# A change to a kernel

A Trainium2 kernel in Tile. Each change is traced through the code before it is run; then its result is given, and at the end why.

## The inputs

The reference program's inputs, by name, type and shape:

~~~text
x: float32 [16, 1024, 256]
adj: int32 [16, 1024, 1024]
L0_gnn_W: float32 [4, 256, 64]
L0_gnn_a_src: float32 [4, 5, 64]
L0_gnn_a_dst: float32 [4, 5, 64]
L0_gnn_bias: float32 [4, 64]
L0_gnn_ln_gamma: float32 [4, 64]
L0_gnn_ln_beta: float32 [4, 64]
L1_gnn_gamma1: float32 [256]
L1_gnn_beta1: float32 [256]
L1_gnn_gamma2: float32 [256]
L1_gnn_beta2: float32 [256]
L1_gnn_W1: float32 [256, 1024]
L1_gnn_b1: float32 [1024]
L1_gnn_W2: float32 [1024, 256]
L1_gnn_b2: float32 [256]
~~~

## The kernel

This version passes the check below. Parts that the changes do not touch are left out, as marked.

~~~python
import math
from contextlib import ExitStack
import concourse.bass as bass
import concourse.tile as tile
from concourse import mybir
from concourse._compat import with_exitstack
from concourse.masks import make_identity
F32 = mybir.dt.float32
BF16 = mybir.dt.bfloat16
I32 = mybir.dt.int32
U8 = mybir.dt.uint8
AF = mybir.ActivationFunctionType
OP = mybir.AluOpType
PSUM = bass.MemoryType.PSUM
P = 128
NEG0 = -1e9
NEG1 = -1e30
EPS_HEAD = 1e-6
EPS = 1e-5
LOW = 1e-30
HIGH = 1e20
@with_exitstack
# ... lines 23 to 43 left out
):
    nc = tc.nc
    B, N, D = x.shape
    H0, _, HO = w0.shape
    T = a_src.shape[2]
    DFF = w1.shape[1]
    H1 = 8
    HD = D // H1
    NB = N // P
    DC = D // P
    FC = DFF // P
    HALF = 512
    NH = N // HALF
    BPH = HALF // P
    Q = 32
    PAIR = 2
    GB = 2
    QUAD = 4
    WAIT0 = 10.0
    WAIT1 = 4
    SCALE1 = 1.0 / math.sqrt(HD)
    assert H0 * HO == D and PAIR * HO == P and H0 * Q == P and DC * P == D and NB * P == N
    const = ctx.enter_context(tc.tile_pool(name="const", bufs=1))
    one = ctx.enter_context(tc.tile_pool(name="one", bufs=1))
    two = ctx.enter_context(tc.tile_pool(name="two", bufs=2))
    three = ctx.enter_context(tc.tile_pool(name="three", bufs=3))
    six = ctx.enter_context(tc.tile_pool(name="six", bufs=6))
    small = ctx.enter_context(tc.tile_pool(name="small", bufs=4))
    ps_s = ctx.enter_context(tc.tile_pool(name="ps_s", bufs=4, space=PSUM))
    ps_a = ctx.enter_context(tc.tile_pool(name="ps_a", bufs=2, space=PSUM))
    ps_o = ctx.enter_context(tc.tile_pool(name="ps_o", bufs=2, space=PSUM))
    ident = const.tile([P, P], F32, name="ident")
    make_identity(nc, ident)
    identb = const.tile([P, P], BF16, name="identb")
    nc.vector.tensor_copy(identb, ident)
    spread = const.tile([P, P], F32, name="spread")
# ... lines 80 to 82 left out
    unit = const.tile([P, H1 // QUAD, Q], F32, name="unit")
# ... lines 84 to 86 left out
    mhalf = const.tile([P, BPH * H0], F32, name="mhalf")
    nc.vector.memset(mhalf, -0.5)
    NR = NB * (H1 + 2 * H0)
    okr = const.tile([P, NR], F32, name="okr")
    nc.vector.memset(okr, 1.0)
    types = const.tile([P, B * NB], F32, name="types")
    w0e = const.tile([P, DC, D + H0], F32, name="w0e")
# ... lines 94 to 96 left out
    wsrc = const.tile([P, DC, P], F32, name="wsrc")
    nc.vector.memset(wsrc, 0.0)
    for src, dst in ((a_src, wsrc.rearrange("p c (h q) -> p c h q", q=Q)[:, :, :, 0]), (a_dst, w0e[:, :, D : D + H0])):
        a = one.tile([P, H0, HO, T], F32, name="h")
# ... lines 101 to 104 left out
        for c in range(DC):
            t = two.tile([P, H0, HO], F32, name="z")
            nc.vector.tensor_mul(t, w0e[:, c, 0:D].rearrange("p (h e) -> p h e", e=HO), a[:, :, :, 0])
            nc.vector.tensor_reduce(dst[:, c, :], t, axis=mybir.AxisListType.X, op=OP.add)
    def rows(src, name):
        t = const.tile([P, D], F32, name=name)
        nc.scalar.dma_start(t, bass.AP(tensor=src.tensor, offset=src.offset, ap=[[0, P], [1, D]]))
        return t
    columns = []
    for name, src in (("g1_c", gamma1), ("be1_c", beta1), ("g2_c", gamma2), ("be2_c", beta2)):
        t = const.tile([P, DC], F32, name=name)
        nc.scalar.dma_start(t, src.rearrange("(c p) -> p c", p=P))
        columns.append(t)
    bias0_r = rows(bias0, "bias0_r")
    lng0_r = rows(lng0, "lng0_r")
    lnb0_r = rows(lnb0, "lnb0_r")
    g1_r = rows(gamma1, "g1_r")
    be1_r = rows(beta1, "be1_r")
    b2_r = rows(b2, "b2_r")
    nc.vector.tensor_sub(b2_r, b2_r, be1_r)
    w1_sb = const.tile([P, DC, DFF], F32, name="w1_sb")
    nc.scalar.dma_start(w1_sb, w1.rearrange("(c p) f -> p c f", p=P))
    w2_sb = const.tile([P, FC, D], F32, name="w2_sb")
    nc.scalar.dma_start(w2_sb, w2.rearrange("(c p) d -> p c d", p=P))
    b1_sb = const.tile([P, FC], F32, name="b1_sb")
    nc.scalar.dma_start(b1_sb, b1.rearrange("c p -> p c"))
    g1_c, be1_c, g2_c, be2_c = columns
    pb = ps_o.tile([P, FC], F32, name="po")
# ... lines 133 to 140 left out
    def power(src, n, name):
        r = small.tile([P, n], F32, name=name)
        nc.gpsimd.tensor_tensor(r, src, mhalf[:, :n], op=OP.pow)
        return r
    def statistics(src, mv):
        st = small.tile([P, 6], F32, name="st")
        nc.vector.bn_stats(st, src)
        nc.vector.bn_aggr(mv, st)
    def normalise(dst, src):
        mv = small.tile([P, 2], F32, name="mv")
        statistics(src, mv)
        v = small.tile([P, 1], F32, name="v")
        nc.vector.tensor_scalar(v, mv[:, 1:2], EPS, None, op0=OP.add)
        r = power(v, 1, "r")
        nc.vector.tensor_scalar(dst, src, mv[:, 0:1], r, op0=OP.subtract, op1=OP.mult)
    def transpose_rows(dst, src, scale=None, shift=None):
        pt = ps_s.tile([P, DC, GB, P], F32, name="ps")
        for g in range(GB):
            for c in range(DC):
                nc.tensor.transpose(pt[:, c, g, :], src[:, g, c * P : (c + 1) * P], ident)
        pt = pt.rearrange("p c g q -> p c (g q)")
        if scale is None:
            nc.scalar.copy(dst, pt)
        else:
            for c in range(DC):
                nc.scalar.activation(
                    dst[:, c, :], pt[:, c, :], AF.Identity, bias=shift[:, c : c + 1], scale=scale[:, c : c + 1]
                )
    def load_x(t, b, k, count):
        nc.sync.dma_start(t, x[b, k * P : (k + count) * P, :].rearrange("(g p) d -> p g d", p=P))
    adj_blocks = {}
    def load_adj(i):
        b, k = divmod(i, NB)
        if b < B:
            ak = adj_blocks[i] = two.tile([P, N], BF16, name="ak")
            nc.gpsimd.dma_start(ak, adj[b, k * P : (k + 1) * P, :])
    def prepare(b, h, esr):
        for k in range(0, NB, GB):
            xk = two.tile([P, GB, D], F32, name="xk")
            load_x(xk, b, k, GB)
            xT = two.tile([P, DC, GB * P], F32, name="xT")
            transpose_rows(xT, xk)
            yield 1.0
            es = ps_s.tile([P, GB * P], F32, name="ps")
            for c in range(DC):
                nc.tensor.matmul(es, wsrc[:, c, :], xT[:, c, :], start=c == 0, stop=c == DC - 1)
            nc.scalar.copy(esr[:, k * P : (k + GB) * P], es)
            for g in range(GB):
                ph = ps_s.tile([P, D + H0], F32, name="ps")
                for c in range(DC):
                    nc.tensor.matmul(ph, xT[:, c, g * P : (g + 1) * P], w0e[:, c, :], start=c == 0, stop=c == DC - 1)
                nc.vector.tensor_copy(h[:, k + g, :], ph)
            yield 2.7
    def masks(b, mask):
        for k in range(NB):
            i = b * NB + k
            ak = adj_blocks.pop(i)
            pt = ps_s.tile([P, NB, P], BF16, name="ps")
            for j in range(NB):
                nc.tensor.transpose(pt[:, j, :], ak[:, j * P : (j + 1) * P], identb)
            nc.vector.tensor_copy(mask[k // BPH][:, :, k % BPH * P : (k % BPH + 1) * P], pt)
            nc.scalar.activation(ak, ak, AF.Square, bias=mhalf[:, 0:1], accum_out=types[:, i : i + 1])
            load_adj(i + 2)
            yield 1.0
    def values0(h, factors, dinv, v0):
        ed = h[:, :, D : D + H0]
        nc.scalar.activation(factors, ed, AF.Exp)
        nc.scalar.activation(dinv, ed, AF.Exp, scale=-0.99)
        for k in range(NB):
            v = v0[:, k].rearrange("p h e -> p (h e)")
            nc.gpsimd.tensor_add(v, h[:, k, 0:D], bias0_r)
            nc.gpsimd.tensor_mul(v0[:, k], v0[:, k], factors[:, k, :, None].to_broadcast([P, H0, HO]))
    def attention0(b, h, v0, esr, dinv, factors, mask, rinv, x1, v1, nT, later):
        groups = [(n, pair) for n in range(NH) for pair in range(H0 // PAIR)]
        steps = [(n, pair, j2) for n, pair in groups for j2 in range(0, NB, 2)]
        def spread_factor(n, pair):
            cb = two.tile([P, PAIR, HALF], F32, name="cb")
            pbs = [ps_s.tile([P, HALF], F32, name="ps") for _ in range(PAIR)]
            for e in range(PAIR):
                q = slice((pair * PAIR + e) * Q, (pair * PAIR + e + 1) * Q)
                nc.tensor.matmul(pbs[e], spread[q, :], esr[q, n * HALF : (n + 1) * HALF], start=True, stop=True)
            for e in range(PAIR):
                nc.scalar.activation(cb[:, e, :], pbs[e], AF.Exp, scale=0.99)
            return cb
        def weights(cb, n, pair, j2):
            ps = []
            for jb in (j2, j2 + 1):
                p = three.tile([P, PAIR, HALF], F32, name="p0")
                for e in range(PAIR):
                    hd = pair * PAIR + e
                    nc.vector.scalar_tensor_tensor(
                        p[:, e, :], cb[:, e, :], dinv[:, jb, hd : hd + 1], mask[n][:, jb, :], op0=OP.max, op1=OP.mult
                    )
                ps.append(p)
            return ps
        def products(ps, pair, j2, av, sums):
            for i, p in enumerate(ps):
                for e in range(PAIR):
                    for q in range(HO // Q):
                        at = e * HO + q * Q
                        nc.tensor.matmul(
                            av[at : at + Q, :],
                            v0[:, j2 + i, pair * PAIR + e, q * Q : (q + 1) * Q],
                            p[:, e, :],
                            start=j2 + i == 0,
                            stop=j2 + i == NB - 1,
                        )
            for e in range(PAIR):
                for i, p in enumerate(ps):
                    at = e * HO + i * Q
                    hd = pair * PAIR + e
                    nc.tensor.matmul(
                        sums[at : at + Q, :],
                        factors[:, j2 + i, hd : hd + 1].to_broadcast([P, Q]),
                        p[:, e, :],
                        start=j2 == 0,
                        stop=j2 == NB - 2,
                    )
        cbs = {groups[0]: spread_factor(*groups[0])}
        yield 1.0
        ps = weights(cbs[groups[0]], *steps[0])
        yield 0.5
        for i, (n, pair, j2) in enumerate(steps):
            if j2 == 0:
                av = ps_a.tile([P, HALF], F32, name="acc")
                sums = ps_a.tile([P, HALF], F32, name="acc")
# ... lines 267 to 274 left out
            if j2 == NB - 2:
                if pair == 0:
                    oT = one.tile([P, H0 // PAIR, HALF], F32, name="oT0")
                nc.scalar.copy(oT[:, pair, :], av)
                sT = one.tile([P, HALF], F32, name="sT")
                nc.vector.tensor_copy(sT, sums)
                later.append([1, totals(n, pair, sT, rinv)])
                if pair == H0 // PAIR - 1:
                    later.append([2, after0(b, n, oT, rinv, h, x1[n], v1[n], nT[n])])
    def totals(n, pair, sT, rinv):
        pt = ps_s.tile([P, BPH, P], F32, name="ps")
        for q in range(BPH):
            nc.tensor.transpose(pt[:, q, :], sT[:, q * P : (q + 1) * P], ident)
        parts = pt.rearrange("p k (e i z) -> p k e i z", e=PAIR, z=Q)
        total = small.tile([P, BPH, PAIR], F32, name="total")
        nc.vector.tensor_copy(total, parts[:, :, :, 0, 0])
        nc.vector.tensor_add(total, total, parts[:, :, :, 1, 0])
        nc.vector.reciprocal(rinv[:, n * BPH : (n + 1) * BPH, pair * PAIR : (pair + 1) * PAIR], total)
        yield 0
    def after0(b, n, oT, rinv, h, x1, v1, nT):
        blocks = slice(n * BPH, (n + 1) * BPH)
        heads = [P, BPH * H0, HO]
        rowwise = [P, BPH, D]
        xl = one.tile(rowwise, F32, name="xl")
        load_x(xl, b, n * BPH, BPH)
        nc.gpsimd.tensor_add(xl, xl, lnb0_r[:, None, :].to_broadcast(rowwise))
        o = two.tile(rowwise, F32, name="o0")
        oh = o.rearrange("p g (h e) -> p (g h) e", e=HO)
        for q in range(0, BPH, GB):
            pt = ps_s.tile([P, GB, D], F32, name="ps")
            for g in range(GB):
                for pair in range(H0 // PAIR):
                    nc.tensor.transpose(
                        pt[:, g, pair * P : (pair + 1) * P], oT[:, pair, (q + g) * P : (q + g + 1) * P], ident
                    )
            nc.vector.tensor_mul(
                o[:, q : q + GB, :].rearrange("p g (h e) -> p (g h) e", e=HO),
                pt.rearrange("p g (h e) -> p (g h) e", e=HO),
                rinv[:, n * BPH + q : n * BPH + q + GB, :]
                .rearrange("p g h -> p (g h)")[:, :, None]
                .to_broadcast([P, GB * H0, HO]),
            )
        nc.vector.scalar_tensor_tensor(o, o, 0.0, h[:, blocks, 0:D], op0=OP.max, op1=OP.add)
        s = small.tile([P, BPH * H0], F32, name="s0")
        nc.vector.tensor_reduce(s, oh, axis=mybir.AxisListType.X, op=OP.add)
        nc.vector.scalar_tensor_tensor(
            oh, s[:, :, None].to_broadcast(heads), -1.0 / HO, oh, op0=OP.mult, op1=OP.add
        )
        sq = one.tile(rowwise, F32, name="oT0")
        nc.scalar.activation(sq, o, AF.Square)
        v = small.tile([P, BPH * H0], F32, name="v0s")
        nc.vector.tensor_reduce(v, sq.rearrange("p g (h e) -> p (g h) e", e=HO), axis=mybir.AxisListType.X, op=OP.add)
        nc.vector.tensor_scalar(v, v, 1.0 / HO, EPS_HEAD, op0=OP.mult, op1=OP.add)
        nc.gpsimd.tensor_mul(o, o, lng0_r[:, None, :].to_broadcast(rowwise))
        r = power(v, BPH * H0, "r0")
        nc.vector.tensor_mul(oh, oh, r[:, :, None].to_broadcast(heads))
        nc.vector.tensor_add(o, o, xl)
        mv = small.tile([P, BPH, 2], F32, name="mv0")
        for g in range(BPH):
            statistics(o[:, g, :], mv[:, g, :])
        v2 = small.tile([P, 2, BPH], F32, name="v2")
        nc.vector.tensor_scalar(v2[:, 0, :], mv[:, :, 1], 1.0 + EPS, EPS * EPS, op0=OP.mult, op1=OP.add)
        nc.vector.tensor_scalar(v2[:, 1, :], mv[:, :, 1], EPS, None, op0=OP.add)
        r2 = power(v2.rearrange("p i g -> p (i g)"), 2 * BPH, "r2")
        for i, dst in enumerate((v1, x1)):
            for g in range(BPH):
                nc.vector.tensor_scalar(
                    dst[:, g, :],
                    o[:, g, :],
                    mv[:, g, 0:1],
                    r2[:, i * BPH + g : i * BPH + g + 1],
                    op0=OP.subtract,
                    op1=OP.mult,
                )
        nc.gpsimd.tensor_add(x1, x1, be1_r[:, None, :].to_broadcast(rowwise))
        yield WAIT0
        for g in range(0, BPH, GB):
            transpose_rows(nT[:, :, g * P : (g + GB) * P], v1[:, g : g + GB, :], g1_c, be1_c)
            yield 0
    def attention1(nT, v1, mask, done):
        def weights(n, quad, jb):
            keys = slice(jb % BPH * P, (jb % BPH + 1) * P)
            tiles = [ps_s.tile([P, HALF], F32, name="ps") for _ in range(QUAD)]
# ... lines 358 to 361 left out
            for e in range(0, QUAD, PAIR):
                p = six.tile([P, PAIR, HALF], F32, name="p")
# ... lines 364 to 367 left out
            return ps
        def products(n, quad, jb, ps, av, sums):
            for e in range(QUAD):
                hd = quad * QUAD + e
                nc.tensor.matmul(
                    av[e * Q : (e + 1) * Q, :],
                    v1[jb // BPH][:, jb % BPH, hd * HD : (hd + 1) * HD],
                    ps[e // PAIR][:, e % PAIR, :],
                    start=jb == 0,
                    stop=jb == NB - 1,
                )
            for e in range(QUAD):
                nc.tensor.matmul(
                    sums[e * Q : (e + 1) * Q, :],
                    unit[:, quad, :],
                    ps[e // PAIR][:, e % PAIR, :],
                    start=quad == 0 and jb == 0,
                    stop=quad == H1 // QUAD - 1 and jb == NB - 1,
                )
        steps = [(n, quad, jb) for n in range(NH) for quad in range(H1 // QUAD) for jb in range(NB)]
        LAG = 2
        ready = {}
        for i in range(len(steps) + LAG):
# ... lines 391 to 395 left out
            if jb == 0:
                av = ps_o.tile([P, HALF], F32, name="po")
                if quad == 0:
                    sums = ps_o.tile([P, HALF], F32, name="po")
                    oT = one.tile([P, H1 // QUAD + 1, HALF], F32, name="oT1")
            products(n, quad, jb, ready.pop(i - LAG), av, sums)
            yield 3.0
            if jb == NB - 1:
                nc.vector.tensor_copy(oT[:, quad, :], av)
                if quad == H1 // QUAD - 1:
                    nc.vector.tensor_copy(oT[:, H1 // QUAD, :], sums)
                    done(n, oT)
    def finish1(n, oT, x1, rinv, yT):
        rowwise = [P, BPH, D]
        pt = ps_s.tile([P, BPH, P], F32, name="ps")
        for q in range(BPH):
            nc.tensor.transpose(pt[:, q, :], oT[:, H1 // QUAD, q * P : (q + 1) * P], ident)
        nc.vector.reciprocal(
            rinv[:, n * BPH : (n + 1) * BPH, :].rearrange("p k (g e) -> p k g e", e=QUAD),
            pt.rearrange("p k (e z) -> p k z e", z=Q)[:, :, 0 : H1 // QUAD, :],
        )
        yield
        o = two.tile(rowwise, F32, name="o0")
        for q in range(0, BPH, GB):
            pt = ps_s.tile([P, GB, D], F32, name="ps")
            for g in range(GB):
                for quad in range(H1 // QUAD):
                    nc.tensor.transpose(
                        pt[:, g, quad * P : (quad + 1) * P], oT[:, quad, (q + g) * P : (q + g + 1) * P], ident
                    )
            nc.vector.tensor_mul(
                o[:, q : q + GB, :].rearrange("p g (h e) -> p (g h) e", e=HD),
                pt.rearrange("p g (h e) -> p (g h) e", e=HD),
                rinv[:, n * BPH + q : n * BPH + q + GB, :]
                .rearrange("p g h -> p (g h)")[:, :, None]
                .to_broadcast([P, GB * H1, HD]),
            )
        nc.gpsimd.tensor_mul(o, o, g1_r[:, None, :].to_broadcast(rowwise))
        nc.gpsimd.tensor_add(o, o, x1)
        mv = small.tile([P, BPH, 2], F32, name="mv1")
        for g in range(BPH):
            statistics(o[:, g, :], mv[:, g, :])
        v = small.tile([P, BPH], F32, name="v1s")
        nc.vector.tensor_scalar(v, mv[:, :, 1], EPS, None, op0=OP.add)
        r = power(v, BPH, "r1")
        nc.gpsimd.tensor_add(x1, x1, b2_r[:, None, :].to_broadcast(rowwise))
        nc.gpsimd.tensor_add(x1, x1, o)
        for g in range(BPH):
            nc.vector.tensor_scalar(o[:, g, :], o[:, g, :], mv[:, g, 0:1], r[:, g : g + 1], op0=OP.subtract, op1=OP.mult)
        for _ in range(WAIT1):
            yield
        for g in range(0, BPH, GB):
            transpose_rows(yT[:, :, g * P : (g + GB) * P], o[:, g : g + GB, :])
            yield
    def in_range(values):
        for op, bound in ((OP.max, LOW), (OP.min, HIGH)):
            seen = small.tile([P, NR], F32, name="seen")
            nc.vector.scalar_tensor_tensor(seen, values, bound, values, op0=op, op1=OP.is_equal)
            nc.vector.tensor_tensor(okr, okr, seen, op=OP.min)
    def mlp(b, n, yT, x1):
        for q in range(0, BPH, GB):
            hid = []
            for f in range(FC):
                if f % 4 == 0:
                    hid.append(three.tile([P, 4, GB * P], F32, name="hid"))
                ph = ps_s.tile([P, GB * P], F32, name="ps")
# ... lines 462 to 472 left out
            for g in range(GB):
                k = n * BPH + q + g
                po = ps_o.tile([P, D], F32, name="po")
# ... lines 476 to 483 left out
                z = two.tile([P, D], F32, name="z")
                nc.vector.tensor_add(z, po, x1[:, q + g, :])
                normalise(z, z)
                nc.sync.dma_start(out[b, k * P : (k + 1) * P, :], z)
                yield 3.5
    handed = {}
    def layer0():
        later = []
        def between(main):
            for cost in main:
                yield cost
                for item in list(later):
                    item[0] -= cost
                    if item[0] <= 0:
                        wait = next(item[1], None)
                        if wait is None:
                            later.remove(item)
                        else:
                            item[0] = wait
                            yield 1.0
        for b in range(B):
            seen = two.tile([P, NR], F32, name="ranges")
            rinv1 = seen[:, 0 : NB * H1].rearrange("p (k h) -> p k h", h=H1)
            rinv0 = seen[:, NB * H1 : NB * (H1 + H0)].rearrange("p (k h) -> p k h", h=H0)
            factors = seen[:, NB * (H1 + H0) : NR].rearrange("p (k h) -> p k h", h=H0)
            h = one.tile([P, NB, D + H0], F32, name="h")
            esr = one.tile([P, N], F32, name="esr")
            yield from between(prepare(b, h, esr))
            dinv = two.tile([P, NB, H0], F32, name="dinv")
            v0 = one.tile([P, NB, H0, HO], F32, name="v0")
            values0(h, factors, dinv, v0)
            mask = [two.tile([P, NB, HALF], U8, name=f"mask{n}") for n in range(NH)]
            yield from between(masks(b, mask))
            x1 = [three.tile([P, BPH, D], F32, name="x1") for _ in range(NH)]
            v1 = [three.tile([P, BPH, D], F32, name="v1") for _ in range(NH)]
            nT = [three.tile([P, DC, HALF], F32, name="nT") for _ in range(NH)]
            handed[b] = seen, rinv1, mask, x1, v1, nT
            yield from between(attention0(b, h, v0, esr, dinv, factors, mask, rinv0, x1, v1, nT, later))
        yield from between(1.0 for _ in range(3 * int(WAIT0)))
    def layer1():
        for b in range(B):
            seen, rinv1, mask, x1, v1, nT = handed.pop(b)
            late = []
            def between(main):
                for cost in main:
                    yield cost
                    if late and next(late[0], late) is late:
                        late.pop(0)
            yT = [two.tile([P, DC, HALF], F32, name="yT") for _ in range(NH)]
            yield from between(
                attention1(nT, v1, mask, lambda n, oT: late.append(finish1(n, oT, x1[n], rinv1, yT[n])))
            )
            yield from between(mlp(b, 0, yT[0], x1[0]))
            while late:
                for _ in late.pop(0):
                    yield 0.0
            in_range(seen)
            yield from mlp(b, 1, yT[1], x1[1])
    WORK0 = NB // GB * 3.7 + NB * 1.0 + 1.5 + NB * H0 // 2 * 2.7 + 10.0
    WORK1 = 3.0 * (NH * NB * H1 // QUAD) + NB * (1.75 * FC // 4 + 3.5)
    AHEAD = 1.2
    load_adj(0)
    load_adj(1)
# ... lines 547 to 562 left out
    right = const.tile([P, B * NB], F32, name="right")
    nc.vector.tensor_scalar(right, types, N / 4, None, op0=OP.is_equal)
    nc.vector.tensor_reduce(ok, right, axis=mybir.AxisListType.X, op=OP.min)
    least = const.tile([P, 1], F32, name="least_r")
# ... lines 567 to 589 left out
):
    nc = tc.nc
    B, N, D = x.shape
    H0, _, HO = w0.shape
    T = a_src.shape[2]
    DFF = w1.shape[1]
    H1 = 8
    HD = D // H1
    NB = N // P
    DC = D // P
    FC = DFF // P
    HALF = 512
    NH = N // HALF
    BPH = HALF // P
    R = H0 * T
    G = 32
    SCALE1 = 1.0 / math.sqrt(HD)
    assert H0 * HO == D and R <= G and DC * P == D and NB * P == N
    const = ctx.enter_context(tc.tile_pool(name="const", bufs=1))
    one = ctx.enter_context(tc.tile_pool(name="one", bufs=1))
    two = ctx.enter_context(tc.tile_pool(name="two", bufs=2))
    three = ctx.enter_context(tc.tile_pool(name="three", bufs=3))
    small = ctx.enter_context(tc.tile_pool(name="small", bufs=4))
    ps_s = ctx.enter_context(tc.tile_pool(name="ps_s", bufs=2, space=PSUM))
    ps_t = ctx.enter_context(tc.tile_pool(name="ps_t", bufs=2, space=PSUM))
    ps_o = ctx.enter_context(tc.tile_pool(name="ps_o", bufs=2, space=PSUM))
    ident = const.tile([P, P], F32, name="ident")
    make_identity(nc, ident)
    sel = const.tile([3 * G, R], BF16, name="sel")
# ... lines 619 to 621 left out
    mhalf = const.tile([P, H0], F32, name="mhalf")
    nc.vector.memset(mhalf, -0.5)
    w0_sb = const.tile([P, DC, H0, HO], F32, name="w0_sb")
# ... lines 625 to 628 left out
    for name, src in (("asrc", a_src), ("adst", a_dst)):
        a = const.tile([P, DC, 3 * G], F32, name=name)
# ... lines 631 to 637 left out
    def rows(src, name):
        t = const.tile([P, D], F32, name=name)
        nc.scalar.dma_start(t, bass.AP(tensor=src.tensor, offset=src.offset, ap=[[0, P], [1, D]]))
        return t
    bias0_r = rows(bias0, "bias0_r")
    lng0_r = rows(lng0, "lng0_r")
    lnb0_r = rows(lnb0, "lnb0_r")
    g1_r = rows(gamma1, "g1_r")
    be1_r = rows(beta1, "be1_r")
    g2_r = rows(gamma2, "g2_r")
    be2_r = rows(beta2, "be2_r")
    b2_r = rows(b2, "b2_r")
    w1_sb = const.tile([P, DC, DFF], F32, name="w1_sb")
    nc.scalar.dma_start(w1_sb, w1.rearrange("(c p) f -> p c f", p=P))
    w2_sb = const.tile([P, FC, D], F32, name="w2_sb")
    nc.scalar.dma_start(w2_sb, w2.rearrange("(c p) d -> p c d", p=P))
    b1_sb = const.tile([P, FC], F32, name="b1_sb")
    nc.scalar.dma_start(b1_sb, b1.rearrange("c p -> p c"))
    def rstd(var, eps, n):
        v = small.tile([P, n], F32, name=f"v{n}")
        nc.vector.tensor_scalar(v, var, eps, None, op0=OP.add)
        r = small.tile([P, n], F32, name=f"r{n}")
        nc.gpsimd.tensor_tensor(r, v, mhalf[:, :n], op=OP.pow)
        return r
    def normalise(dst, src):
        st = small.tile([P, 6], F32, name="st")
        nc.vector.bn_stats(st, src)
        mv = small.tile([P, 2], F32, name="mv")
        nc.vector.bn_aggr(mv, st)
        r = rstd(mv[:, 1:2], EPS, 1)
        nc.vector.tensor_scalar(dst, src, mv[:, 0:1], r, op0=OP.subtract, op1=OP.mult)
    def norm_affine(dst, src, g, b):
        t = two.tile([P, D], F32, name="na")
        normalise(t, src)
        nc.gpsimd.tensor_mul(t, t, g)
        nc.gpsimd.tensor_add(dst, t, b)
    def transpose_rows(dst, src, k):
        pt = ps_t.tile([P, BPH, P], F32, name="pt")
        for c in range(DC):
            nc.tensor.transpose(pt[:, c, :], src[:, k, c * P : (c + 1) * P], ident)
        nc.scalar.copy(dst[:, :, k * P : (k + 1) * P], pt[:, :DC, :])
    def prepare(xb):
        xT = two.tile([P, DC, N], F32, name="fT")
        for k in range(NB):
            transpose_rows(xT, xb, k)
        h = one.tile([P, NB, D], F32, name="h")
        for k in range(NB):
            ph = ps_o.tile([P, D], F32, name="po")
            for c in range(DC):
                nc.tensor.matmul(ph, xT[:, c, k * P : (k + 1) * P], w0f[:, c, :], start=c == 0, stop=c == DC - 1)
            nc.vector.tensor_copy(h[:, k, :], ph)
        hT = one.tile([P, DC, N], F32, name="big")
        for m in range(DC):
            ph = ps_s.tile([P, N], F32, name="ps")
            for n in range(NH):
                cols = slice(n * HALF, (n + 1) * HALF)
                for c in range(DC):
                    nc.tensor.matmul(
                        ph[:, cols], w0f[:, c, m * P : (m + 1) * P], xT[:, c, cols], start=c == 0, stop=c == DC - 1
                    )
            nc.scalar.copy(hT[:, m, :], ph)
        parts = []
        for name, a in zip(("es3", "ed3"), avec):
            pe = ps_s.tile([P, N], F32, name="ps")
            for n in range(NH):
                cols = slice(n * HALF, (n + 1) * HALF)
                for c in range(DC):
                    nc.tensor.matmul(pe[: 3 * G, cols], a[:, c, :], hT[:, c, cols], start=c == 0, stop=c == DC - 1)
            e3 = two.tile([3 * G, N], BF16, name=name)
            rest = one.tile([3 * G, N], F32, name="rest")
            nc.scalar.copy(e3, pe[: 3 * G, :])
            for g in (1, 2):
                s = slice(g * G, (g + 1) * G)
                nc.vector.tensor_sub(rest[s], pe[s, :], e3[s])
                nc.vector.tensor_copy(e3[s], rest[s])
            s = slice(2 * G, 3 * G)
            nc.vector.tensor_sub(rest[s], rest[s], e3[s])
            nc.vector.tensor_copy(e3[s], rest[s])
            parts.append(e3)
        return h, parts[0], parts[1]
    def masks(b, k, neg1):
        ak = two.tile([P, N], I32, name="ak")
        nc.sync.dma_start(ak, adj[b, k * P : (k + 1) * P, :])
        mt = two.tile([P, T, N], U8, name="mt")
        for t in range(T):
            nc.gpsimd.tensor_scalar(mt[:, t, :], ak, float(t + 1), None, op0=OP.is_equal)
        neg0 = two.tile([P, N], F32, name="neg0")
        nc.gpsimd.tensor_scalar(neg0, ak, 0.0, NEG0, op0=OP.is_equal, op1=OP.mult)
        nc.gpsimd.tensor_scalar(neg1[:, k, :], ak, 0.0, NEG1, op0=OP.is_le, op1=OP.mult)
        return mt, neg0
    def logits0(k, hd, es3, ed3, mt, neg0, sums):
        w = two.tile([P, N], F32, name="w")
        for t in range(T):
            yield
            r = hd * T + t
            e = ps_s.tile([P, N], F32, name="ps")
# ... lines 734 to 749 left out
        p = three.tile([P, N], F32, name="p")
        nc.vector.scalar_tensor_tensor(p, w, 0.01, w, op0=OP.mult, op1=OP.max)
        mx = small.tile([P, 1], F32, name="mx")
        nc.vector.tensor_tensor_reduce(p, p, neg0, 1.0, -3e38, OP.add, OP.max, mx)
        nmx = small.tile([P, 1], F32, name="nmx")
        nc.vector.tensor_scalar(nmx, mx, -1.0, None, op0=OP.mult)
        nc.scalar.activation(p, p, AF.Exp, bias=nmx, scale=1.0, accum_out=sums[:, hd : hd + 1])
        return p
    def after0(k, av, sums, xb, h, x1, nrm):
        rinv = small.tile([P, H0], F32, name="rinv0")
        nc.vector.reciprocal(rinv, sums)
        o = two.tile([P, H0, HO], F32, name="o")
        nc.vector.tensor_mul(o, av, rinv[:, :, None].to_broadcast([P, H0, HO]))
        of = o.rearrange("p h e -> p (h e)")
        nc.gpsimd.tensor_add(of, of, bias0_r)
        nc.vector.scalar_tensor_tensor(of, of, 0.0, h[:, k, :], op0=OP.max, op1=OP.add)
        mv = small.tile([P, H0, 2], F32, name="mv0")
        for hd in range(H0):
            st = small.tile([P, 6], F32, name="st")
            nc.vector.bn_stats(st, o[:, hd, :])
            nc.vector.bn_aggr(mv[:, hd, :], st)
        r = rstd(mv[:, :, 1], EPS_HEAD, H0)
        nc.vector.tensor_sub(o, o, mv[:, :, 0:1].to_broadcast([P, H0, HO]))
        nc.vector.tensor_mul(o, o, r[:, :, None].to_broadcast([P, H0, HO]))
        nc.gpsimd.tensor_mul(of, of, lng0_r)
        nc.gpsimd.tensor_add(of, of, lnb0_r)
        nc.gpsimd.tensor_add(of, of, xb[:, k, :])
        normalise(x1[:, k, :], of)
        norm_affine(nrm[:, k, :], x1[:, k, :], g1_r, be1_r)
    def logits1(k, hd, nT, neg1, sums, mxs):
        c, q = divmod(hd * HD, P)
        s = ps_s.tile([P, N], F32, name="ps")
# ... lines 782 to 786 left out
        p = three.tile([P, N], F32, name="p")
        mx = mxs[:, hd : hd + 1]
        nc.vector.tensor_tensor_reduce(p, s, neg1[:, k, :], SCALE1, -3e38, OP.add, OP.max, mx)
        nmx = small.tile([P, 1], F32, name="nmx")
        nc.vector.tensor_scalar(nmx, mx, -1.0, None, op0=OP.mult)
        nc.scalar.activation(p, p, AF.Exp, bias=nmx, scale=1.0, accum_out=sums[:, hd : hd + 1])
        return p
    def after1(k, av, sums, mxs, x1, xs, yT):
        edge = small.tile([P, H1], F32, name="edge")
        nc.vector.tensor_scalar(edge, mxs, NEG1 / 10, None, op0=OP.is_gt)
        rinv = small.tile([P, H1], F32, name="rinv1")
# ... lines 798 to 801 left out
        o = two.tile([P, H1, HD], F32, name="o")
        nc.vector.tensor_mul(o, av, rinv[:, :, None].to_broadcast([P, H1, HD]))
        of = o.rearrange("p h e -> p (h e)")
# ... lines 805 to 807 left out
        y = two.tile([P, 1, D], F32, name="y")
        norm_affine(y[:, 0, :], of, g2_r, be2_r)
        pt = ps_t.tile([P, BPH, P], F32, name="pt")
# ... lines 811 to 813 left out
    def mlp(b, yT, xs):
        for n in range(NH):
            cols = slice(n * HALF, (n + 1) * HALF)
            hid = one.tile([P, FC, HALF], F32, name="big")
            for f in range(FC):
                ph = ps_s.tile([P, HALF], F32, name="ps")
# ... lines 820 to 824 left out
            for q in range(BPH):
                k = n * BPH + q
                po = ps_o.tile([P, D], F32, name="po")
# ... lines 828 to 831 left out
                z = two.tile([P, D], F32, name="z")
# ... lines 833 to 835 left out
    def attention(nheads, width, front, values, after):
        todo = [(k, hd) for k in range(NB) for hd in range(nheads)]
        acc, weights, turned = {}, {}, {}
        def products(k, hd):
            if hd == 0:
                acc[k] = ps_o.tile([P, nheads, width], F32, name="po")
            pT = turned.pop((k, hd))
            for j in range(NB):
                nc.tensor.matmul(
                    acc[k][:, hd, :],
                    pT[:, j, :],
                    values[:, j, hd * width : (hd + 1) * width],
                    start=j == 0,
                    stop=j == NB - 1,
                )
                if j % BPH == BPH - 1:
                    yield
            if hd == nheads - 1:
                after(k, acc.pop(k))
        def turn(k, hd):
            p = weights.pop((k, hd))
            pT = turned[k, hd] = three.tile([P, NB, P], F32, name="pT")
            for g in range(NH):
                pt = ps_t.tile([P, BPH, P], F32, name="pt")
                for q in range(BPH):
                    j = g * BPH + q
                    nc.tensor.transpose(pt[:, q, :], p[:, j * P : (j + 1) * P], ident)
                nc.scalar.copy(pT[:, g * BPH : (g + 1) * BPH, :], pt)
                yield
        def logits(k, hd):
            weights[k, hd] = yield from front(k, hd)
# ... lines 867 to 871 left out
    with tc.For_i(0, B) as b:
        xb = two.tile([P, NB, D], F32, name="xb")
        nc.sync.dma_start(xb, x[b].rearrange("(k p) d -> p k d", p=P))
        h, es3, ed3 = prepare(xb)
        neg1 = one.tile([P, NB, N], BF16, name="neg1")
        x1 = one.tile([P, NB, D], F32, name="x1")
        nrm = one.tile([P, NB, D], F32, name="nrm")
        nT = two.tile([P, DC, N], F32, name="fT")
        sums, mxs, extra = {}, {}, {}
        def front0(k, hd):
            if hd == 0:
                extra[k] = masks(b, k, neg1)
                sums[k] = small.tile([P, H0], F32, name="sums0")
            return (yield from logits0(k, hd, es3, ed3, *extra[k], sums[k]))
        def done0(k, av):
            after0(k, av, sums.pop(k), xb, h, x1, nrm)
            transpose_rows(nT, nrm, k)
        attention(H0, HO, front0, h, done0)
        xs = one.tile([P, NB, D], F32, name="xs")
        yT = two.tile([P, DC, N], F32, name="fT")
        def front1(k, hd):
            if hd == 0:
                sums[k] = small.tile([P, H1], F32, name="sums1")
                mxs[k] = small.tile([P, H1], F32, name="mxs1")
            yield
            return logits1(k, hd, nT, neg1, sums[k], mxs[k])
        def done1(k, av):
            after1(k, av, sums.pop(k), mxs.pop(k), x1, xs, yT)
        attention(H1, HD, front1, nrm, done1)
        mlp(b, yT, xs)
@with_exitstack
def tile_two_graph_layers(ctx: ExitStack, tc: tile.TileContext, *args: bass.AP):
    nc = tc.nc
    pool = ctx.enter_context(tc.tile_pool(name="outcome", bufs=1))
    ok = pool.tile([P, 1], F32, name="ok")
    fast_path(tc, *args, ok)
    verdict = pool.tile([1, 1], I32, name="verdict")
    with tc.tile_pool(name="ps_v", bufs=1, space=PSUM) as ps_v, tc.tile_pool(name="sb_v", bufs=1) as sb_v:
        ident = sb_v.tile([P, P], F32, name="ident_v")
        make_identity(nc, ident)
        row = ps_v.tile([1, P], F32, name="row")
        nc.tensor.transpose(row, ok, ident)
        least = sb_v.tile([1, 1], F32, name="least")
# ... lines 915 to 921 left out
_INS = [
# ... lines 923 to 926 left out
def kernel(**inputs):
# ... lines 928 to 938 left out
    for name in _INS:
        a = _np.ascontiguousarray(laid[name])
        arrays[f"in_{name}_dram"] = a
        args.append(nc.dram_tensor(f"in_{name}_dram", a.shape, _mybir.dt.from_np(a.dtype), kind="ExternalInput").ap())
    shape = tuple(laid["x"].shape)
    args.append(nc.dram_tensor("out_0_dram", shape, F32, kind="ExternalOutput").ap())
# ... lines 945 to 949 left out
~~~

## The check

Each version is built for the chip and then run in the instruction-level simulator with its race detector on. The run must end, and the outputs must be finite and agree with the reference within bounds. A version can fail by a data race, a semaphore race, a deadlock, NaN or inf, wrong values, a read of memory that it has not written, or a refusal by the build. The simulator fills memory that was never written with NaN and refuses most reads of bytes that still belong to an earlier tile. Tile gives a tile its slot at its first write; tiles of one tag take their slots in the order in which the code first writes them, while other ready work may be reordered; a deadlock over slots is found when the kernel is built. The race detector takes semaphore waits and drains, with what follows from them, as order. Queue order serves between TensorE's matmuls and transposes, except in the row-tile case below; on another engine it does not order a compute instruction's write after an earlier compute instruction's read, whatever the distance. It also counts as data races, when nothing orders them, two engines on one PSUM bank and 32-partition quadrant, reads included; two matmuls from different row tiles of one tiling mode into one bank and quadrant; and two Pool instructions in which different Q7 cores both read or both write the same 16 partitions, the cores being counted from each operand's start partition. A wait on an engine's compute instruction covers its earlier compute instructions. Most reads of SBUF or PSUM bytes last written under another tensor's name are refused, padding included.

## Change 1, to the kernel above

~~~diff
--- before.py
+++ after.py
@@ -60,7 +60,7 @@
     GB = 2
     QUAD = 4
     WAIT0 = 10.0
-    WAIT1 = 4
+    WAIT1 = 7
     SCALE1 = 1.0 / math.sqrt(HD)
     assert H0 * HO == D and PAIR * HO == P and H0 * Q == P and DC * P == D and NB * P == N
     const = ctx.enter_context(tc.tile_pool(name="const", bufs=1))
@@ -68,7 +68,7 @@
     two = ctx.enter_context(tc.tile_pool(name="two", bufs=2))
     three = ctx.enter_context(tc.tile_pool(name="three", bufs=3))
     six = ctx.enter_context(tc.tile_pool(name="six", bufs=6))
-    small = ctx.enter_context(tc.tile_pool(name="small", bufs=4))
+    small = ctx.enter_context(tc.tile_pool(name="small", bufs=3))
     ps_s = ctx.enter_context(tc.tile_pool(name="ps_s", bufs=4, space=PSUM))
     ps_a = ctx.enter_context(tc.tile_pool(name="ps_a", bufs=2, space=PSUM))
     ps_o = ctx.enter_context(tc.tile_pool(name="ps_o", bufs=2, space=PSUM))
@@ -97,7 +97,7 @@
     wsrc = const.tile([P, DC, P], F32, name="wsrc")
     nc.vector.memset(wsrc, 0.0)
     for src, dst in ((a_src, wsrc.rearrange("p c (h q) -> p c h q", q=Q)[:, :, :, 0]), (a_dst, w0e[:, :, D : D + H0])):
-        a = one.tile([P, H0, HO, T], F32, name="h")
+        a = one.tile([P, H0, HO, T], F32, name="hb")
         nc.scalar.dma_start(
             a.rearrange("p h e t -> p (h e t)"),
             bass.AP(tensor=src.tensor, offset=src.offset, ap=[[0, P], [1, H0 * HO * T]]),
@@ -116,9 +116,10 @@
         nc.scalar.dma_start(t, src.rearrange("(c p) -> p c", p=P))
         columns.append(t)
     bias0_r = rows(bias0, "bias0_r")
+    nbias0_r = rows(bias0, "nbias0_r")
+    nc.vector.tensor_scalar(nbias0_r, nbias0_r, -1.0, None, op0=OP.mult)
     lng0_r = rows(lng0, "lng0_r")
     lnb0_r = rows(lnb0, "lnb0_r")
-    g1_r = rows(gamma1, "g1_r")
     be1_r = rows(beta1, "be1_r")
     b2_r = rows(b2, "b2_r")
     nc.vector.tensor_sub(b2_r, b2_r, be1_r)
@@ -146,13 +147,11 @@
         st = small.tile([P, 6], F32, name="st")
         nc.vector.bn_stats(st, src)
         nc.vector.bn_aggr(mv, st)
-    def normalise(dst, src):
-        mv = small.tile([P, 2], F32, name="mv")
-        statistics(src, mv)
-        v = small.tile([P, 1], F32, name="v")
-        nc.vector.tensor_scalar(v, mv[:, 1:2], EPS, None, op0=OP.add)
-        r = power(v, 1, "r")
-        nc.vector.tensor_scalar(dst, src, mv[:, 0:1], r, op0=OP.subtract, op1=OP.mult)
+    def scale_shift(dst, src, mean, r, n):
+        t = small.tile([P, n], F32, name=f"t{n}")
+        nc.vector.scalar_tensor_tensor(t, mean, -1.0, r, op0=OP.mult, op1=OP.mult)
+        for g in range(n):
+            nc.scalar.activation(dst[:, g, :], src[:, g, :], AF.Identity, bias=t[:, g : g + 1], scale=r[:, g : g + 1])
     def transpose_rows(dst, src, scale=None, shift=None):
         pt = ps_s.tile([P, DC, GB, P], F32, name="ps")
         for g in range(GB):
@@ -172,14 +171,25 @@
     def load_adj(i):
         b, k = divmod(i, NB)
         if b < B:
-            ak = adj_blocks[i] = two.tile([P, N], BF16, name="ak")
+            ak = adj_blocks[i] = three.tile([P, N], BF16, name="ak")
             nc.gpsimd.dma_start(ak, adj[b, k * P : (k + 1) * P, :])
-    def prepare(b, h, esr):
+    def prepare(b, hb, esr, v0, factors, dinv, mask):
+        def turn_mask(k):
+            i = b * NB + k
+            ak = adj_blocks.pop(i)
+            pt = ps_s.tile([P, NB, P], BF16, name="ps")
+            for j in range(NB):
+                nc.tensor.transpose(pt[:, j, :], ak[:, j * P : (j + 1) * P], identb)
+            nc.scalar.copy(mask[k // BPH][:, :, k % BPH * P : (k % BPH + 1) * P], pt)
+            nc.scalar.activation(ak, ak, AF.Square, bias=mhalf[:, 0:1], accum_out=types[:, i : i + 1])
+            load_adj(i + 3)
         for k in range(0, NB, GB):
             xk = two.tile([P, GB, D], F32, name="xk")
             load_x(xk, b, k, GB)
-            xT = two.tile([P, DC, GB * P], F32, name="xT")
+            xT = one.tile([P, DC, GB * P], F32, name="xT")
             transpose_rows(xT, xk)
+            yield 1.0
+            turn_mask(k)
             yield 1.0
             es = ps_s.tile([P, GB * P], F32, name="ps")
             for c in range(DC):
@@ -189,28 +199,17 @@
                 ph = ps_s.tile([P, D + H0], F32, name="ps")
                 for c in range(DC):
                     nc.tensor.matmul(ph, xT[:, c, g * P : (g + 1) * P], w0e[:, c, :], start=c == 0, stop=c == DC - 1)
-                nc.vector.tensor_copy(h[:, k + g, :], ph)
+                nc.vector.tensor_add(hb[:, k + g, :], ph[:, 0:D], bias0_r)
+                nc.scalar.activation(factors[:, k + g, :], ph[:, D : D + H0], AF.Exp)
+                nc.scalar.activation(dinv[:, k + g, :], ph[:, D : D + H0], AF.Exp, scale=-0.99)
+                for hd in range(H0):
+                    nc.scalar.mul(
+                        v0[:, k + g, hd, :], ph[:, hd * HO : (hd + 1) * HO], factors[:, k + g, hd : hd + 1]
+                    )
             yield 2.7
-    def masks(b, mask):
-        for k in range(NB):
-            i = b * NB + k
-            ak = adj_blocks.pop(i)
-            pt = ps_s.tile([P, NB, P], BF16, name="ps")
-            for j in range(NB):
-                nc.tensor.transpose(pt[:, j, :], ak[:, j * P : (j + 1) * P], identb)
-            nc.vector.tensor_copy(mask[k // BPH][:, :, k % BPH * P : (k % BPH + 1) * P], pt)
-            nc.scalar.activation(ak, ak, AF.Square, bias=mhalf[:, 0:1], accum_out=types[:, i : i + 1])
-            load_adj(i + 2)
+            turn_mask(k + 1)
             yield 1.0
-    def values0(h, factors, dinv, v0):
-        ed = h[:, :, D : D + H0]
-        nc.scalar.activation(factors, ed, AF.Exp)
-        nc.scalar.activation(dinv, ed, AF.Exp, scale=-0.99)
-        for k in range(NB):
-            v = v0[:, k].rearrange("p h e -> p (h e)")
-            nc.gpsimd.tensor_add(v, h[:, k, 0:D], bias0_r)
-            nc.gpsimd.tensor_mul(v0[:, k], v0[:, k], factors[:, k, :, None].to_broadcast([P, H0, HO]))
-    def attention0(b, h, v0, esr, dinv, factors, mask, rinv, x1, v1, nT, later):
+    def attention0(b, hb, v0, esr, dinv, factors, mask, rinv, x1, v1, nT, later):
         groups = [(n, pair) for n in range(NH) for pair in range(H0 // PAIR)]
         steps = [(n, pair, j2) for n, pair in groups for j2 in range(0, NB, 2)]
         def spread_factor(n, pair):
@@ -277,10 +276,10 @@
                     oT = one.tile([P, H0 // PAIR, HALF], F32, name="oT0")
                 nc.scalar.copy(oT[:, pair, :], av)
                 sT = one.tile([P, HALF], F32, name="sT")
-                nc.vector.tensor_copy(sT, sums)
+                nc.scalar.copy(sT, sums)
                 later.append([1, totals(n, pair, sT, rinv)])
                 if pair == H0 // PAIR - 1:
-                    later.append([2, after0(b, n, oT, rinv, h, x1[n], v1[n], nT[n])])
+                    later.append([2, after0(b, n, oT, rinv, hb, x1[n], v1[n], nT[n])])
     def totals(n, pair, sT, rinv):
         pt = ps_s.tile([P, BPH, P], F32, name="ps")
         for q in range(BPH):
@@ -291,13 +290,13 @@
         nc.vector.tensor_add(total, total, parts[:, :, :, 1, 0])
         nc.vector.reciprocal(rinv[:, n * BPH : (n + 1) * BPH, pair * PAIR : (pair + 1) * PAIR], total)
         yield 0
-    def after0(b, n, oT, rinv, h, x1, v1, nT):
+    def after0(b, n, oT, rinv, hb, x1, v1, nT):
         blocks = slice(n * BPH, (n + 1) * BPH)
         heads = [P, BPH * H0, HO]
         rowwise = [P, BPH, D]
         xl = one.tile(rowwise, F32, name="xl")
         load_x(xl, b, n * BPH, BPH)
-        nc.gpsimd.tensor_add(xl, xl, lnb0_r[:, None, :].to_broadcast(rowwise))
+        nc.vector.tensor_add(xl, xl, lnb0_r[:, None, :].to_broadcast(rowwise))
         o = two.tile(rowwise, F32, name="o0")
         oh = o.rearrange("p g (h e) -> p (g h) e", e=HO)
         for q in range(0, BPH, GB):
@@ -314,7 +313,8 @@
                 .rearrange("p g h -> p (g h)")[:, :, None]
                 .to_broadcast([P, GB * H0, HO]),
             )
-        nc.vector.scalar_tensor_tensor(o, o, 0.0, h[:, blocks, 0:D], op0=OP.max, op1=OP.add)
+        nc.vector.tensor_tensor(o, o, nbias0_r[:, None, :].to_broadcast(rowwise), op=OP.max)
+        nc.vector.tensor_add(o, o, hb[:, blocks, :])
         s = small.tile([P, BPH * H0], F32, name="s0")
         nc.vector.tensor_reduce(s, oh, axis=mybir.AxisListType.X, op=OP.add)
         nc.vector.scalar_tensor_tensor(
@@ -325,8 +325,8 @@
         v = small.tile([P, BPH * H0], F32, name="v0s")
         nc.vector.tensor_reduce(v, sq.rearrange("p g (h e) -> p (g h) e", e=HO), axis=mybir.AxisListType.X, op=OP.add)
         nc.vector.tensor_scalar(v, v, 1.0 / HO, EPS_HEAD, op0=OP.mult, op1=OP.add)
-        nc.gpsimd.tensor_mul(o, o, lng0_r[:, None, :].to_broadcast(rowwise))
         r = power(v, BPH * H0, "r0")
+        nc.vector.tensor_mul(o, o, lng0_r[:, None, :].to_broadcast(rowwise))
         nc.vector.tensor_mul(oh, oh, r[:, :, None].to_broadcast(heads))
         nc.vector.tensor_add(o, o, xl)
         mv = small.tile([P, BPH, 2], F32, name="mv0")
@@ -336,17 +336,14 @@
         nc.vector.tensor_scalar(v2[:, 0, :], mv[:, :, 1], 1.0 + EPS, EPS * EPS, op0=OP.mult, op1=OP.add)
         nc.vector.tensor_scalar(v2[:, 1, :], mv[:, :, 1], EPS, None, op0=OP.add)
         r2 = power(v2.rearrange("p i g -> p (i g)"), 2 * BPH, "r2")
-        for i, dst in enumerate((v1, x1)):
-            for g in range(BPH):
-                nc.vector.tensor_scalar(
-                    dst[:, g, :],
-                    o[:, g, :],
-                    mv[:, g, 0:1],
-                    r2[:, i * BPH + g : i * BPH + g + 1],
-                    op0=OP.subtract,
-                    op1=OP.mult,
-                )
-        nc.gpsimd.tensor_add(x1, x1, be1_r[:, None, :].to_broadcast(rowwise))
+        scale_shift(v1, o, mv[:, :, 0], r2[:, 0:BPH], BPH)
+        ratio = small.tile([P, BPH], F32, name="ratio")
+        nc.vector.tensor_mul(ratio, v2[:, 0, :], r2[:, 0:BPH])
+        nc.vector.tensor_mul(ratio, ratio, r2[:, BPH : 2 * BPH])
+        for g in range(BPH):
+            nc.vector.scalar_tensor_tensor(
+                x1[:, g, :], v1[:, g, :], ratio[:, g : g + 1], be1_r, op0=OP.mult, op1=OP.add
+            )
         yield WAIT0
         for g in range(0, BPH, GB):
             transpose_rows(nT[:, :, g * P : (g + GB) * P], v1[:, g : g + GB, :], g1_c, be1_c)
@@ -401,9 +398,9 @@
             products(n, quad, jb, ready.pop(i - LAG), av, sums)
             yield 3.0
             if jb == NB - 1:
-                nc.vector.tensor_copy(oT[:, quad, :], av)
+                nc.scalar.mul(oT[:, quad, :], av, g1_c[:, quad : quad + 1])
                 if quad == H1 // QUAD - 1:
-                    nc.vector.tensor_copy(oT[:, H1 // QUAD, :], sums)
+                    nc.scalar.copy(oT[:, H1 // QUAD, :], sums)
                     done(n, oT)
     def finish1(n, oT, x1, rinv, yT):
         rowwise = [P, BPH, D]
@@ -430,18 +427,16 @@
                 .rearrange("p g h -> p (g h)")[:, :, None]
                 .to_broadcast([P, GB * H1, HD]),
             )
-        nc.gpsimd.tensor_mul(o, o, g1_r[:, None, :].to_broadcast(rowwise))
-        nc.gpsimd.tensor_add(o, o, x1)
+        nc.vector.tensor_add(o, o, x1)
         mv = small.tile([P, BPH, 2], F32, name="mv1")
         for g in range(BPH):
             statistics(o[:, g, :], mv[:, g, :])
         v = small.tile([P, BPH], F32, name="v1s")
         nc.vector.tensor_scalar(v, mv[:, :, 1], EPS, None, op0=OP.add)
         r = power(v, BPH, "r1")
-        nc.gpsimd.tensor_add(x1, x1, b2_r[:, None, :].to_broadcast(rowwise))
-        nc.gpsimd.tensor_add(x1, x1, o)
-        for g in range(BPH):
-            nc.vector.tensor_scalar(o[:, g, :], o[:, g, :], mv[:, g, 0:1], r[:, g : g + 1], op0=OP.subtract, op1=OP.mult)
+        nc.vector.tensor_add(x1, x1, b2_r[:, None, :].to_broadcast(rowwise))
+        nc.vector.tensor_add(x1, x1, o)
+        scale_shift(o, o, mv[:, :, 0], r, BPH)
         for _ in range(WAIT1):
             yield
         for g in range(0, BPH, GB):
@@ -481,10 +476,14 @@
                         start=f == 0,
                         stop=f == FC - 1,
                     )
-                z = two.tile([P, D], F32, name="z")
-                nc.vector.tensor_add(z, po, x1[:, q + g, :])
-                normalise(z, z)
-                nc.sync.dma_start(out[b, k * P : (k + 1) * P, :], z)
+                z = two.tile([P, 1, D], F32, name="z")
+                nc.vector.tensor_add(z[:, 0, :], po, x1[:, q + g, :])
+                mv = small.tile([P, 2], F32, name="mv")
+                statistics(z[:, 0, :], mv)
+                v = small.tile([P, 1], F32, name="v")
+                nc.vector.tensor_scalar(v, mv[:, 1:2], EPS, None, op0=OP.add)
+                scale_shift(z, z, mv[:, 0:1], power(v, 1, "r"), 1)
+                nc.sync.dma_start(out[b, k * P : (k + 1) * P, :], z[:, 0, :])
                 yield 3.5
     handed = {}
     def layer0():
@@ -502,23 +501,21 @@
                             item[0] = wait
                             yield 1.0
         for b in range(B):
-            seen = two.tile([P, NR], F32, name="ranges")
+            seen = three.tile([P, NR], F32, name="ranges")
             rinv1 = seen[:, 0 : NB * H1].rearrange("p (k h) -> p k h", h=H1)
             rinv0 = seen[:, NB * H1 : NB * (H1 + H0)].rearrange("p (k h) -> p k h", h=H0)
             factors = seen[:, NB * (H1 + H0) : NR].rearrange("p (k h) -> p k h", h=H0)
-            h = one.tile([P, NB, D + H0], F32, name="h")
+            hb = one.tile([P, NB, D], F32, name="hb")
             esr = one.tile([P, N], F32, name="esr")
-            yield from between(prepare(b, h, esr))
             dinv = two.tile([P, NB, H0], F32, name="dinv")
             v0 = one.tile([P, NB, H0, HO], F32, name="v0")
-            values0(h, factors, dinv, v0)
             mask = [two.tile([P, NB, HALF], U8, name=f"mask{n}") for n in range(NH)]
-            yield from between(masks(b, mask))
+            yield from between(prepare(b, hb, esr, v0, factors, dinv, mask))
             x1 = [three.tile([P, BPH, D], F32, name="x1") for _ in range(NH)]
             v1 = [three.tile([P, BPH, D], F32, name="v1") for _ in range(NH)]
             nT = [three.tile([P, DC, HALF], F32, name="nT") for _ in range(NH)]
             handed[b] = seen, rinv1, mask, x1, v1, nT
-            yield from between(attention0(b, h, v0, esr, dinv, factors, mask, rinv0, x1, v1, nT, later))
+            yield from between(attention0(b, hb, v0, esr, dinv, factors, mask, rinv0, x1, v1, nT, later))
         yield from between(1.0 for _ in range(3 * int(WAIT0)))
     def layer1():
         for b in range(B):
@@ -542,8 +539,8 @@
     WORK0 = NB // GB * 3.7 + NB * 1.0 + 1.5 + NB * H0 // 2 * 2.7 + 10.0
     WORK1 = 3.0 * (NH * NB * H1 // QUAD) + NB * (1.75 * FC // 4 + 3.5)
     AHEAD = 1.2
-    load_adj(0)
-    load_adj(1)
+    for i in range(3):
+        load_adj(i)
     with tc.manual_schedule(engines={mybir.EngineType.PE}):
         first, second = layer0(), layer1()
         at0, at1 = 0.0, 0.0
~~~

### Trace

**Step 1, the hunks in order.**
1. `WAIT1` goes from 4 to 7.
2. Pool `small` goes from 4 to 3 slots per tag.
3. Setup tile `a` takes tag `hb` instead of `h`.
4. `nbias0_r` is added to `const` and negated; `g1_r` leaves.
5. `normalise` gives way to `scale_shift`, with tags `t1` and `t4`.
6. `ak` moves to `three`.
7. `prepare` gains `turn_mask` and writes `hb`, `factors`, `dinv`, `v0` straight from PSUM. `xT` moves to `one`. `masks` and `values0` go.
8. `sT` is filled by ScalarE.
9. `after0`: several ops move from Pool to VectorE, `max` with `nbias0_r`, `x1` from `v1 * ratio`.
10. `attention1`: `oT` evacuated by ScalarE and scaled by `g1_c`.
11. `finish1`: no `g1_r`, ops on VectorE, `scale_shift`.
12. `mlp`: `z` is `[P, 1, D]` with `scale_shift`.
13. `layer0`: `ranges` has three slots; `hb`, `dinv`, `v0`, `mask` exist before `prepare`.
14. Three adjacency blocks are preloaded.

**Step 2, shapes and space.** `PAIR * HO == P` gives HO=64, `H0 * Q == P` gives H0=4, so D=256, DC=2, HD=32. The `load_x` and half sizes agree with N=1024, NB=8, BPH=4. Per partition: `ak` +2048, `xT` −2048, `h` 8320 to `hb` 8192, `ranges` +512, small `seen` −512, `nbias0_r` against `g1_r` 0. `t1`, `t4` and `ratio` are a few dozen bytes a slot, while some fifteen small tags lose one. Growth is not positive. Tile `a` takes 1024·T bytes; the second routine's `R <= G` gives T ≤ 8, so at most 8192, equal to `hb`.

**Step 3, does moving the bias keep the values?** Before, `v0` held (h+bias)·factor, so the quotient was A+bias, and then max(A+bias, 0)+h. Now `v0` is h·factor, the quotient is A, and `max` with −bias plus `hb` = h+bias gives max(A+bias, 0)+h. `hb` gets `ph[:, 0:D] + bias0_r`, and `nbias0_r` is loaded and negated under its own name. The algebra matches.

**Step 4, `v1` and `x1`.** `scale_shift` has t = −mean·r and computes r·o − mean·r. For `v1`, r = `r2[:, 0:4]`, as i=0 was before. `ratio` = v2₀ · v2₀^(−½) · (var+EPS)^(−½), so v1·ratio = (o−mean)(var+EPS)^(−½), the old `x1`, plus `be1_r`. `v2` and `r2` are [P,8] viewed as i then g, so the slices fit.

**Step 5, gamma1 on `oT`.** Row e·32+d of `av` for `quad` is channel quad·128+row. `g1_c` is laid `"(c p) -> p c"`, so column `quad` holds that channel. `sums` is copied unscaled. Dividing by the row sum later commutes with the factor, and `x1` still carries be1. This closes. In `finish1`, `x1 += o` is traced before the in-place `scale_shift(o, o, ...)`, and Tile orders that write after the reads.

**Step 6, operand rules.** `tensor_add(hb, ph[:, 0:D], bias0_r)` has one PSUM input. ScalarE reads `ph` and bf16 `pt` from PSUM and writes only SBUF; reads of any dtype are legal there. Scale and bias operands are `[P,1]` fp32; the Trainium skill's page "ScalarE: Activation LUTs" permits per-partition scale and bias. Does ScalarE read stale `factors` as scale, written by its previous instruction? Engine order alone would not serve, but the tiles are tracked and Tile places the wait. VectorE and ScalarE both read the `ph` bank; the PSUM page makes that a collision if simultaneous, and Tile serialises two engines on one bank.

**Step 7, adjacency ring.** Blocks 0, 1, 2 are loaded. `turn_mask(0)` pops 0 and loads 3; `turn_mask(1)` pops 1 and loads 4; k=2 pops 2. A middle call, i=9, was loaded at i=6. The last calls are stopped by `if b < B`. Every pop finds its key, three are outstanding, and three slots exist. The reload is traced after the block's transposes and in-place Square.

**Step 8, can `hb(b+1)` block behind `after0(b,1)`?** There is one slot. `after0(b,1)` is appended with 2, the last `totals` with 1, both after the last printed main yield. In `prepare(b+1)`: transposes, yield 1.0, totals runs, `after0` is at 1. `turn_mask(0)`, yield 1.0, `after0` reaches 0 and runs, including `tensor_add(o, o, hb[:, blocks, :])`. Only then come the `ph` matmuls and the first `hb` write. The read precedes the write in PE order, so no cycle. `v0` and `esr`, one slot each, are last read by matmuls of `attention0(b)`, already in PE order.

**Step 9, `mask` is now written earlier.** Two slots; `mask0(b+2)` is first written about 1 unit into `prepare(b+2)`. It needs layer 1's use of `mask0(b)` over. Costs of `prepare`: 4·(1+1+2.7+1)=22.8; before, 4·3.7+8=22.8, so `WORK0` = 77.5 still fits. The driving loop is left out. If `AHEAD = 1.2` bounds the lead in batches, layer 0 at 2.0 means layer 1 at 0.8; attention1 is 96 of `WORK1`, about 0.65 with FC=8 and 0.73 with FC=4. The old masks are released by then. `ranges(b+2)` is written near the same point while `in_range(seen)` for b comes after the first `mlp` half, near 0.82; the third slot closes that gap. `dinv` is not read by layer 1.

**Step 10, `x1`, `v1`, `nT`, three slots.** The second tile of b+1 needs the first of b. `v1` frees at the end of attention1(b). `x1[0](b)` frees after `mlp(b,0)`, close to `after0(b+1,1)`. If that `x1` write is late, does it hold PE? It reads `v1`, `ratio` and `be1_r`; `o` is no longer held by it, and the `nT` transposes read `v1` only. Other ready VectorE work may go ahead.

**Step 11, `WAIT1` = 7.** `finish1` has 1+7+2 yields, so 11 resumptions end it. For n=0, half n=1 gives 16 yields of 3.0, so `yT[0]` is whole before `mlp(b, 0, ...)`. For n=1, `while late` drains the rest before `mlp(b, 1, ...)`. `oT1` is last read on the second or third resumption, while the next `oT1` write comes eight steps on. `o0` has two slots: one `finish1` tile held, since `late[0]` alone advances, and one short-lived `after0` tile.

**Step 12, `small` with 3.** Every small tile is created and consumed inside one unyielded segment. Per tag one or two are live, so three slots serve. `t4` serves both routines in the same way.

**Step 13, unwritten bytes and stale names.** `ranges`: factors come in `prepare` for all eight blocks, rinv0 from `totals`, rinv1 from `finish1`, all before `in_range`. `sums` covers partitions at e·64+i·32, all four quadrants, so `sT` is whole. No printed fast-path line still names `g1_r`, `h`, `normalise` or `masks`. Omitted parts of `attention0`, `attention1`, `weights` and `mlp` are not judged.

**Step 14, weighing.** No fault follows from printed lines. The riskiest accesses are the earlier first write of `mask0(b+2)` and the first write of `hb(b+1)`. The latter is closed by the second `yield 1.0` after `turn_mask(k)`, the former by the lead bound if the unseen loop keeps it. The remaining danger is a slot deadlock there. The forecast is a pass.

Verdict before the run: it passes the check (chance of passing: 85 in 100).

### Result

The version passed the check. It also gave the right result on a Trainium2 chip.

## Why change 1 passed

A near version deadlocked:

~~~text
DeadlockException: Deadlock detected!
Tile ranges_18399 (needed by I-18555, InstActivation from kernel.py::203) is waiting for a slot of tag 'ranges' (without tag= or offset=, a tile's tag is its name) of pool 'two' (bufs=2); all of that tag's slots are held by ranges_14449, ranges_16424.
Tile xk_20345 (needed by I-20346, InstDMACopy from kernel.py::169) is waiting for a slot of tag 'xk' (without tag= or offset=, a tile's tag is its name) of pool 'two' (bufs=2); all of that tag's slots are held by xk_18787, xk_18952.
[cut]
~~~

From that version to this one:

~~~diff
--- before.py
+++ after.py
@@ -502,5 +502,5 @@
                             yield 1.0
         for b in range(B):
-            seen = two.tile([P, NR], F32, name="ranges")
+            seen = three.tile([P, NR], F32, name="ranges")
             rinv1 = seen[:, 0 : NB * H1].rearrange("p (k h) -> p k h", h=H1)
             rinv0 = seen[:, NB * H1 : NB * (H1 + H0)].rearrange("p (k h) -> p k h", h=H0)
~~~

The easiest place to break was the slot of `ranges`. `factors` is a slice of `seen`. The old kernel first wrote it in `values0`, after all of `prepare`. Now `nc.scalar.activation(factors[:, k + g, :], ph[:, D : D + H0], AF.Exp)` writes it in the first trip, after two yields of 1.0.

The tile of batch b stays in use until layer 1 runs `in_range(seen)`, after the first `mlp` half. With two slots, batch b+2 needs that slot at its first `factors` write. The near version's message shows this: `ranges_18399`, needed by an `InstActivation`, waits while `ranges_14449` and `ranges_16424` hold both slots. Likely these are three successive batches.

The way back is likely through TensorE, under `manual_schedule`. The unwritten `factors` keeps `ph` in its PSUM slot, so later PE work of layer 0 stops. Layer 1's PE work queued behind it, which `finish1` needs before `in_range` can run, stops too. The `xk` wait is likely a consequence.

`seen = three.tile([P, NR], F32, name="ranges")` lets batch b+2 start while batch b is still held. The passing kernel, with two slots, was protected by the late first write in `values0`. The rule that a tile takes its slot at its first write is given with the check; the message shows the full tag. The interleaving loop is left out, so the exact margin is not shown.

The trace in hindsight. Step 9 decided it: it set the first write of `ranges(b+2)` against `in_range(seen)` near 0.82 and concluded "the third slot closes that gap". The near version's deadlock bears that out.

Step 14 then named `mask0(b+2)` and `hb(b+1)` as the riskiest accesses and left out `ranges`, the one that the run shows to be critical.

Step 6 is false in "written by its previous instruction": the `dinv` activation stands between the `factors` write and the first `nc.scalar.mul`. Step 8 is loose in "The read precedes the write in PE order": the read of `hb` and its first write are both VectorE instructions, and only the transposes and matmuls that they depend on stand in PE order.

Step 9 rests on the left-out driving loop, as it says. Step 8's place for the last yield of `attention0` rests on left-out lines, and step 10's remark on other VectorE work is a guess. The pass settles the doubts on slots of `mask`, `hb`, `x1` and `small` for this build. The chip's right result is separate evidence for the values.

To carry over. When a fusion moves the first write of a tile earlier in one of two interleaved pipelines, compare that new point with the other pipeline's last read of the tile that holds the slot, and count the slots of that tag, including tiles reached only through a slice such as `factors`.
